# Moving the first unit of each supertile ahead of the loop edge in the PE and copy programs, and a separate semaphore for freeing the pairs buffer

A Trainium2 kernel in raw Bass, reviewed for correctness before it was run.

## The reference

~~~python
import numpy as np
import jax
import jax.numpy as jnp
def _softmax(x, axis=-1):
    return jax.nn.softmax(x, axis=axis)
def _gelu(x):
    return jax.nn.gelu(x, approximate=True)
def _silu(x):
    return jax.nn.silu(x)
def _sigmoid(x):
    return jax.nn.sigmoid(x)
def _layernorm(x, axis=-1, eps=1e-05):
    m = jnp.mean(x, axis=axis, keepdims=True)
    v = jnp.var(x, axis=axis, keepdims=True)
    return (x - m) / jnp.sqrt(v + eps)
def _scatter_add(tgt, idx, src, axis=0):
    return tgt.at[idx].add(src)
def _segment_sum(src, seg, n):
    return jax.ops.segment_sum(src, seg, n)
kernel_name = 'mk_rec_standalone_d1_rec_r8_b642ab'
def setup_inputs(seed: int=0):
    np.random.seed(seed)
    _w = jnp.asarray
    def _rec_inputs():
        import jax
        import jax.numpy as jnp
        _rk = jax.random.key(seed)
        r_embeddings = 8.78143e-05 + 1.00007 * jax.random.normal(jax.random.fold_in(_rk, 1), (2048, 27, 128), jnp.float32)
        return r_embeddings
    r_embeddings = _rec_inputs()
    def _L0_rec_setup():
        import jax, jax.numpy as jnp
        import numpy as np
        NUM_FEATURES = 27
        FEATURE_DIM = 128
        BATCH = 2048
        _TRIU_I, _TRIU_J = np.triu_indices(NUM_FEATURES, k=1)
        key = jax.random.key(seed)
        embeddings = jax.random.normal(key, (BATCH, NUM_FEATURES, FEATURE_DIM), dtype=jnp.float32)
        return {'embeddings': embeddings}
    _L0_rec_all = _L0_rec_setup()
    _L0_rec_in = {k: v for k, v in _L0_rec_all.items() if k in ()}
    del _L0_rec_all
    return {'r_embeddings': r_embeddings}
def reference(r_embeddings):
    import jax
    import jax.numpy as jnp
    def _L0_rec_ref(embeddings):
        import jax, jax.numpy as jnp
        import numpy as np
        NUM_FEATURES = 27
        FEATURE_DIM = 128
        BATCH = 2048
        _TRIU_I, _TRIU_J = np.triu_indices(NUM_FEATURES, k=1)
        B = embeddings.shape[0]
        interactions = jnp.einsum('bfd,bgd->bfg', embeddings, embeddings)
        flat_interactions = interactions[:, _TRIU_I, _TRIU_J]
        flat_embeddings = embeddings.reshape(B, -1)
        return jnp.concatenate([flat_embeddings, flat_interactions], axis=1)
    y = _L0_rec_ref(r_embeddings)
    return y
_drawn_inputs = setup_inputs
def setup_inputs(seed=0):
    import zlib
    import numpy as np
    out = dict(_drawn_inputs(seed))
    spreads = {}
    factors = {}
    for name, (base, spread) in spreads.items():
        noise = np.random.default_rng([zlib.crc32(name.encode()), seed]).standard_normal(out[name].shape)
        drawn = base * np.exp(spread * noise) if base else spread * noise
        out[name] = jnp.asarray(drawn.astype(out[name].dtype))
    for name, factor in factors.items():
        out[name] = (out[name] * factor).astype(out[name].dtype)
    return out
~~~

## The kernel before

This version passed the check below.

~~~python
from contextlib import ExitStack
import concourse.bass as bass
from concourse import mybir
F32 = mybir.dt.float32
ALU = mybir.AluOpType
P = 128
QUAD = 32
GROUP = P // QUAD
TILES_PER_SUPER = 4
BANK = 512
def build(nc, x, out):
    batches, feats, dim = x.shape
    assert dim == P and feats <= QUAD and batches % (P * TILES_PER_SUPER) == 0
    flat = feats * dim
    n_pairs = feats * (feats - 1) // 2
    firsts = feats - 1
    supers = batches // (P * TILES_PER_SUPER)
    assert supers >= 2
    groups = P // GROUP
    units = 4
    gram_unit = groups // units
    assert gram_unit * P == 2 * BANK
    tr_cut = [(feats * u + units - 1) // units for u in range(units + 1)]
    turn_cut = [(firsts * u + units - 1) // units for u in range(units + 1)]
    pair_at = [f * firsts - f * (f - 1) // 2 for f in range(feats)]
    fills = TILES_PER_SUPER * units + units
    with ExitStack() as ctx:
        def sb(name, shape):
            return ctx.enter_context(nc.sbuf_tensor(name, shape, F32))
        def sem(name):
            return ctx.enter_context(nc.semaphore(name))
        ident = sb("ident", [P, P])
        tile_x = [sb(f"tile_x{s}", [P, feats, dim]) for s in range(TILES_PER_SUPER)]
        xT = [sb(f"xT{s}", [P, P, QUAD]) for s in range(2)]
        gram = sb("gram", [P, TILES_PER_SUPER * groups, firsts])
        pairs = sb("pairs", [P, GROUP, n_pairs])
        tr_ps = [ctx.enter_context(nc.psum_tensor(f"tr_ps{s}", [P, 2, BANK // P, P], F32)) for s in range(2)]
        gram_ps = [ctx.enter_context(nc.psum_tensor(f"gram_ps{s}", [P, gram_unit, P], F32)) for s in range(2)]
        ident_zero = sem("ident_zero")
        consts_ready = sem("consts_ready")
        first_chunk = [sem(f"first_chunk{u}") for u in range(units)]
        x_loaded = [sem(f"x_loaded{s}") for s in range(TILES_PER_SUPER)]
        x_stored = [sem(f"x_stored{s}") for s in range(TILES_PER_SUPER)]
        tr_filled = sem("tr_filled")
        tr_copied = [sem(f"tr_copied{s}") for s in range(2)]
        gram_filled = sem("gram_filled")
        gram_copied = [sem(f"gram_copied{s}") for s in range(2)]
        pairs_stored = sem("pairs_stored")
        def rows(ap, tile):
            return ap[bass.ds(tile * P, P)]
        def halves(u):
            f0, f1 = tr_cut[u], tr_cut[u + 1]
            mid = f0 + (f1 - f0) // 2
            return (f0, mid), (mid, f1)
        def tr_fill(i, pos):
            return pos % 2, fills // 2 * i + pos // 2
        def turn_pos(final):
            return TILES_PER_SUPER * units if final else fills + 1
        block = ctx.enter_context(nc.Block())
        @block.sync
        def _(sp):
            def load(tile, slot):
                sp.dma_start(tile_x[slot][:], rows(x, tile)).then_inc(x_loaded[slot], 16)
            def store(tile, slot):
                dst = rows(out, tile)[:, 0:flat].rearrange("p (f d) -> p f d", f=feats)
                sp.dma_start(dst, tile_x[slot][:]).then_inc(x_stored[slot], 16)
            for u in range(units):
                f0, f1 = tr_cut[u], tr_cut[u + 1]
                sp.dma_start(tile_x[0][:, f0:f1, :], x[0:P, f0:f1, :]).then_inc(first_chunk[u], 16)
            for s in range(1, TILES_PER_SUPER):
                load(s, s)
            for u in range(units):
                sp.wait_ge(first_chunk[u], 16)
            store(0, 0)
            with sp.Fori(0, supers - 1) as i:
                for m in range(1, TILES_PER_SUPER + 1):
                    slot, before = m % TILES_PER_SUPER, m - 1
                    sp.wait_ge(x_loaded[slot], 16 * i + 16)
                    store(4 * i + m, slot)
                    sp.wait_ge(tr_filled, fills * i + 4 * before + 4)
                    sp.wait_ge(x_stored[before], 16 * i + 16)
                    load(4 * i + m + 3, before)
            for m in range(1, TILES_PER_SUPER):
                sp.wait_ge(x_loaded[m], 16 * supers)
                store(4 * (supers - 1) + m, m)
            for s in range(TILES_PER_SUPER):
                sp.wait_ge(x_stored[s], 16 * supers)
        @block.gpsimd
        def _(pool):
            nc.gpsimd.memset(ident[:], 0.0).then_inc(ident_zero, 1)
            pool.wait_ge(ident_zero, 1)
            nc.gpsimd.affine_select(out=ident[:], in_=ident[:], compare_op=ALU.not_equal, fill=1.0, base=0,
                                    pattern=[[-1, P]], channel_multiplier=1).then_inc(consts_ready, 1)
            for s in range(2):
                nc.gpsimd.memset(xT[s][:, :, feats:QUAD], 0.0).then_inc(consts_ready, 1)
            def store_pairs(i, final):
                for u in (units - 2, units - 1):
                    slot, uses = tr_fill(i, turn_pos(final) + u)
                    pool.wait_ge(tr_copied[slot], 2 * (uses + 1))
                dst = out[bass.ds(i * (P * TILES_PER_SUPER), P * TILES_PER_SUPER)]
                dst = dst.rearrange("(t b) n -> t b n", b=GROUP)[:, :, flat:flat + n_pairs]
                pool.dma_start(dst, pairs[:]).then_inc(pairs_stored, 16)
            with pool.Fori(0, supers - 1) as i:
                store_pairs(i, False)
            store_pairs(supers - 1, True)
            pool.wait_ge(pairs_stored, 16 * supers)
        @block.tensor
        def _(pe):
            def transpose_unit(i, m, u):
                slot, uses = tr_fill(i, 4 * m + u)
                s = m % TILES_PER_SUPER
                pe.wait_ge(tr_copied[slot], 2 * uses)
                for half, (f0, f1) in enumerate(halves(u)):
                    for f in range(f0, f1):
                        last = nc.tensor.transpose(tr_ps[slot][:, half, f - f0, :], tile_x[s][:, f, :], ident[:])
                last.then_inc(tr_filled, 1)
            def gram_products(i, m, u):
                slot = u % 2
                pe.wait_ge(gram_copied[slot], 2 * (2 * (4 * i + m) + u // 2))
                src = xT[m % 2]
                for q in range(gram_unit):
                    b0 = (u * gram_unit + q) * GROUP
                    four = src[:, b0:b0 + GROUP, :]
                    last = nc.tensor.matmul(gram_ps[slot][:, q, 0:GROUP * firsts],
                                            four.rearrange("p b f -> p (b f)"), four[:, :, 0:firsts],
                                            start=True, stop=True)
                last.then_inc(gram_filled, 1)
            def wait_xT(i, m):
                for u in (units - 2, units - 1):
                    slot, uses = tr_fill(i, 4 * m + u)
                    pe.wait_ge(tr_copied[slot], 2 * (uses + 1))
            def turn_unit(i, u, final):
                slot, uses = tr_fill(i, turn_pos(final) + u)
                pe.wait_ge(tr_copied[slot], 2 * uses)
                for f in range(turn_cut[u], turn_cut[u + 1]):
                    n = f - turn_cut[u]
                    last = nc.tensor.transpose(tr_ps[slot][:, n // 4, n % 4, :], gram[:, :, f], ident[:])
                last.then_inc(tr_filled, 1)
            def supertile(i, final):
                for m in range(TILES_PER_SUPER):
                    for u in range(units):
                        if (m, u) != (0, 0):
                            if u == 0:
                                wait_xT(i, m)
                            gram_products(i, m, u)
                        ahead, v = m + 1 + (u + 1) // units, (u + 1) % units
                        if final and ahead >= TILES_PER_SUPER:
                            continue
                        if v == 0:
                            s = ahead % TILES_PER_SUPER
                            arrived = 16 * (ahead // TILES_PER_SUPER) + (0 if s == 0 else 16)
                            pe.wait_ge(x_loaded[s], 16 * i + arrived)
                        transpose_unit(i, ahead, v)
                if not final:
                    wait_xT(i, TILES_PER_SUPER)
                    gram_products(i, TILES_PER_SUPER, 0)
                for slot in range(2):
                    pe.wait_ge(gram_copied[slot], 2 * (2 * TILES_PER_SUPER * (i + 1)))
                for u in range(units):
                    turn_unit(i, u, final)
            pe.wait_ge(consts_ready, 3)
            for u in range(units):
                pe.wait_ge(first_chunk[u], 16)
                transpose_unit(0, 0, u)
            pe.wait_ge(x_loaded[1], 16)
            transpose_unit(0, 1, 0)
            wait_xT(0, 0)
            gram_products(0, 0, 0)
            with pe.Fori(0, supers - 1) as i:
                supertile(i, False)
            supertile(supers - 1, True)
        def copy_program(eng, copy, me):
            quads = (2 * me, 2 * me + 1)
            def copy_transposes(i, m, u):
                slot, _ = tr_fill(i, 4 * m + u)
                if u == 0 and not (isinstance(i, int) and 4 * i + m < 2):
                    eng.wait_ge(gram_filled, 16 * i + 4 * m - 4)
                eng.wait_ge(tr_filled, fills * i + 4 * m + u + 1)
                f0, f1 = halves(u)[me]
                copy(xT[m % 2][:, :, f0:f1],
                     tr_ps[slot][:, me, 0:f1 - f0, :].rearrange("p f b -> p b f")).then_inc(tr_copied[slot], 1)
            def copy_blocks(i, m, u):
                slot = u % 2
                eng.wait_ge(gram_filled, 16 * i + 4 * m + u + 1)
                t0 = (m % TILES_PER_SUPER) * groups + u * gram_unit
                for b in quads:
                    part = slice(b * QUAD, (b + 1) * QUAD)
                    last = copy(gram[part, t0:t0 + gram_unit, :],
                                gram_ps[slot][part, :, b * firsts:(b + 1) * firsts])
                last.then_inc(gram_copied[slot], 1)
            def copy_turns(i, u, final):
                slot, _ = tr_fill(i, turn_pos(final) + u)
                if u == 0:
                    eng.wait_ge(pairs_stored, 16 * i)
                eng.wait_ge(tr_filled, fills * i + turn_pos(final) + u + 1)
                mine = [f for f in range(turn_cut[u], turn_cut[u + 1]) if (f - turn_cut[u]) // 4 == me]
                for f in mine:
                    n = f - turn_cut[u]
                    src = tr_ps[slot][:, n // 4, n % 4, :].rearrange("p (b g) -> p b g", b=GROUP)
                    last = copy(pairs[:, :, pair_at[f]:pair_at[f] + firsts - f], src[:, :, f + 1:feats])
                last.then_inc(tr_copied[slot], 1)
            return copy_transposes, copy_blocks, copy_turns
        def run_copies(eng, copy, me):
            copy_transposes, copy_blocks, copy_turns = copy_program(eng, copy, me)
            def supertile(i, final):
                for m in range(TILES_PER_SUPER):
                    for u in range(units):
                        if (m, u) != (0, 0):
                            copy_blocks(i, m, u)
                        ahead, v = m + 1 + (u + 1) // units, (u + 1) % units
                        if final and ahead >= TILES_PER_SUPER:
                            continue
                        copy_transposes(i, ahead, v)
                for u in range(units):
                    copy_turns(i, u, final)
                if not final:
                    copy_blocks(i, TILES_PER_SUPER, 0)
            for u in range(units):
                copy_transposes(0, 0, u)
            copy_transposes(0, 1, 0)
            copy_blocks(0, 0, 0)
            with eng.Fori(0, supers - 1) as i:
                supertile(i, False)
            supertile(supers - 1, True)
        @block.vector
        def _(dve):
            run_copies(dve, nc.vector.tensor_copy, 0)
        @block.scalar
        def _(act):
            run_copies(act, nc.scalar.copy, 1)
def kernel(r_embeddings):
    import numpy as np
    import concourse.bacc as bacc
    from concourse.bass_utils import run_bass_kernel_spmd
    x = np.ascontiguousarray(r_embeddings)
    batches, feats, dim = x.shape
    width = feats * dim + feats * (feats - 1) // 2
    nc = bacc.Bacc("TRN2", target_bir_lowering=False, num_devices=1)
    x_dram = nc.dram_tensor("in_x_dram", x.shape, mybir.dt.from_np(x.dtype), kind="ExternalInput").ap()
    out_dram = nc.dram_tensor("out_dram", (batches, width), F32, kind="ExternalOutput").ap()
    build(nc, x_dram, out_dram)
    result = run_bass_kernel_spmd(nc, [{"in_x_dram": x}], core_ids=[0])
    return result.results[0]["out_dram"]
~~~

## The change

The change deepens the software pipeline across the supertile loop. The transposes of unit (1,1) and the Gram products of unit (0,1) move out of the head of each supertile, into the prologue for the first trip and to the tail of the previous trip for later ones, so that PE has work while the turned Gram blocks are evacuated. VectorE and ScalarE follow the same new order. The pairs buffer is now handed back by GpSimd through `pairs_free`, with one credit at the start and one after each completed store in the loop.

~~~diff
--- before.py
+++ after.py
@@ -45,8 +45,9 @@
         tr_copied = [sem(f"tr_copied{s}") for s in range(2)]
         gram_filled = sem("gram_filled")
         gram_copied = [sem(f"gram_copied{s}") for s in range(2)]
         pairs_stored = sem("pairs_stored")
+        pairs_free = sem("pairs_free")
         def rows(ap, tile):
             return ap[bass.ds(tile * P, P)]
         def halves(u):
             f0, f1 = tr_cut[u], tr_cut[u + 1]
@@ -99,10 +100,13 @@
                     pool.wait_ge(tr_copied[slot], 2 * (uses + 1))
                 dst = out[bass.ds(i * (P * TILES_PER_SUPER), P * TILES_PER_SUPER)]
                 dst = dst.rearrange("(t b) n -> t b n", b=GROUP)[:, :, flat:flat + n_pairs]
                 pool.dma_start(dst, pairs[:]).then_inc(pairs_stored, 16)
+            pool.sem_inc(pairs_free, 1)
             with pool.Fori(0, supers - 1) as i:
                 store_pairs(i, False)
+                pool.wait_ge(pairs_stored, 16 * i + 16)
+                pool.sem_inc(pairs_free, 1)
             store_pairs(supers - 1, True)
             pool.wait_ge(pairs_stored, 16 * supers)
         @block.tensor
         def _(pe):
@@ -138,12 +142,14 @@
                 last.then_inc(tr_filled, 1)
             def supertile(i, final):
                 for m in range(TILES_PER_SUPER):
                     for u in range(units):
-                        if (m, u) != (0, 0):
+                        if (m, u) >= (0, 2):
                             if u == 0:
                                 wait_xT(i, m)
                             gram_products(i, m, u)
+                        if (m, u) < (0, 1):
+                            continue
                         ahead, v = m + 1 + (u + 1) // units, (u + 1) % units
                         if final and ahead >= TILES_PER_SUPER:
                             continue
                         if v == 0:
@@ -157,16 +163,21 @@
                 for slot in range(2):
                     pe.wait_ge(gram_copied[slot], 2 * (2 * TILES_PER_SUPER * (i + 1)))
                 for u in range(units):
                     turn_unit(i, u, final)
+                if not final:
+                    transpose_unit(i, TILES_PER_SUPER + 1, 1)
+                    gram_products(i, TILES_PER_SUPER, 1)
             pe.wait_ge(consts_ready, 3)
             for u in range(units):
                 pe.wait_ge(first_chunk[u], 16)
                 transpose_unit(0, 0, u)
             pe.wait_ge(x_loaded[1], 16)
             transpose_unit(0, 1, 0)
             wait_xT(0, 0)
             gram_products(0, 0, 0)
+            transpose_unit(0, 1, 1)
+            gram_products(0, 0, 1)
             with pe.Fori(0, supers - 1) as i:
                 supertile(i, False)
             supertile(supers - 1, True)
         def copy_program(eng, copy, me):
@@ -190,9 +201,9 @@
                 last.then_inc(gram_copied[slot], 1)
             def copy_turns(i, u, final):
                 slot, _ = tr_fill(i, turn_pos(final) + u)
                 if u == 0:
-                    eng.wait_ge(pairs_stored, 16 * i)
+                    eng.wait_ge(pairs_free, i + 1)
                 eng.wait_ge(tr_filled, fills * i + turn_pos(final) + u + 1)
                 mine = [f for f in range(turn_cut[u], turn_cut[u + 1]) if (f - turn_cut[u]) // 4 == me]
                 for f in mine:
                     n = f - turn_cut[u]
@@ -204,22 +215,28 @@
             copy_transposes, copy_blocks, copy_turns = copy_program(eng, copy, me)
             def supertile(i, final):
                 for m in range(TILES_PER_SUPER):
                     for u in range(units):
-                        if (m, u) != (0, 0):
+                        if (m, u) >= (0, 2):
                             copy_blocks(i, m, u)
+                        if (m, u) < (0, 1):
+                            continue
                         ahead, v = m + 1 + (u + 1) // units, (u + 1) % units
                         if final and ahead >= TILES_PER_SUPER:
                             continue
                         copy_transposes(i, ahead, v)
                 for u in range(units):
                     copy_turns(i, u, final)
                 if not final:
                     copy_blocks(i, TILES_PER_SUPER, 0)
+                    copy_transposes(i, TILES_PER_SUPER + 1, 1)
+                    copy_blocks(i, TILES_PER_SUPER, 1)
             for u in range(units):
                 copy_transposes(0, 0, u)
             copy_transposes(0, 1, 0)
             copy_blocks(0, 0, 0)
+            copy_transposes(0, 1, 1)
+            copy_blocks(0, 0, 1)
             with eng.Fori(0, supers - 1) as i:
                 supertile(i, False)
             supertile(supers - 1, True)
         @block.vector
~~~

## The check

The check is the build for the chip, then a run in the instruction-level simulator with its race detector on. The run must end, and the outputs must be finite and agree with the reference within bounds. The ways it can end:

A. it passes
B. a data race: two accesses to the same memory (SBUF, PSUM or DRAM) that nothing orders, a PSUM bank conflict among them
C. a semaphore race: a wait that different increments can meet, or an increment or clear that is not ordered with a wait and can change what the wait sees
D. deadlock or hang: instructions wait on each other for ever, whether the build finds the cycle, the simulator stops, or the run times out
E. NaN or inf turns up in an output or on the way
F. wrong values: finite, but they differ from the reference by more than the check allows
G. a read of memory that was never written or still holds another tile's data, or an access out of bounds
H. the build refuses the kernel: no space, an operand or instruction that the hardware rules do not allow, or a check of the builder such as low-precision accumulation
I. the chip stops the program with an error

## The review, before the run

Sizes: `feats` = 27, `supers` = 4, `units` = 4, `fills` = 20, and loop trips i = 0..2. `tr_fill` maps a position to `slot = pos % 2` and `uses = 10*i + pos//2`. These numbers are right only if positions follow the order in which PE fills `tr_ps`.

**tr_ps, order of fills (highest risk).**
- The prologue fills positions 0–4 and now also 5, through `transpose_unit(0, 1, 1)`. That is correct.
- A non-final supertile fills positions 6–20. It then runs four turns at `turn_pos(False)` = 21, so positions 21–24.
- The moved call `transpose_unit(i, TILES_PER_SUPER + 1, 1)` comes after those turns, so it is really fill 20i+25. In the old code the same unit was `(i+1, 1, 1)`, position 5 of the next trip, also 20i+25.
- Written as `(i, 5, 1)`, its position is 4*5+1 = 21, the number of the first turn. The formula skips the four turns.

**PE side at i = 0.** `pe.wait_ge(tr_copied[slot], 2 * uses)` becomes `tr_copied[1] >= 20`.
- Turn 0 already waited for exactly that value, so the wait holds nothing back.
- Slot 1 has since held turn 0 (position 21) and turn 2 (position 23). The value needed is 24.
- Turn 3 waits on `tr_copied[0]`, which shows turn 1 copied by both engines. Engine order then covers turn 0, but turn 2 stays unproved.
- PE may therefore write `tr_ps[1]` while VectorE and ScalarE still read turn 2 from it. No later wait stands between the two.

**Copy side at i = 0.** `eng.wait_ge(tr_filled, fills * i + 4 * m + u + 1)` with (m, u) = (5, 1) gives 22.
- `copy_turns` for u = 3 has already waited for 25, so this wait passes at once. The value needed is 26.
- After `copy_blocks(0, 4, 0)`, whose products precede the turns, both engines read `tr_ps[1]` while PE is writing seven transposes into it. These are the same banks and quadrants.
- If this went undetected, `xT[1]` features 7–13 could receive old turn data, giving finite wrong Gram values.

**tr_copied[1] as seen by Pool.** `store_pairs` waits for 24 at i = 0.
- One engine's early increment for the moved unit could stand in for the other's missing turn 2 increment. That is a semaphore ambiguity from the same cause.
- The second wait, on slot 0, is still exact and protects the store. The unordered PE write comes earlier.

**Counts and deadlock.** Each fill still gives one `tr_filled` increment and two `tr_copied` increments, so totals stay at 20 fills per trip. Position 6 of the next trip waits for the right values. The wrong thresholds are too low, so they cannot hang.

**pairs / pairs_free: safe.** One initial credit, then one after `pool.wait_ge(pairs_stored, 16 * i + 16)`. `copy_turns` needs i+1, so counts 1..4 match trips 0..3.

**gram and gram_ps: safe.** `copy_blocks(i, 4, 1)` overwrites gram columns 8–15 only after `copy_turns` has seen all four turns finish. `gram_products(i, 4, 1)` waits for `gram_copied[1] >= 16i+16`, the right value. The `gram_filled` order is unchanged.

**xT reuse: safe.** `copy_transposes(i, 5, 0)` waits for `gram_filled >= 16i+16` before `xT[1]` is overwritten, and unit 1 follows it.

**tile_x: safe.** `x_loaded[1] >= 16i+32` was waited for at position 20. SP's reload thresholds on `tr_filled` still cover the true fills.

**Final supertile: safe.** It fills positions 6–15, then turns at 16–19. Nothing is prefetched.

**Space, shapes, numerics: unchanged.** SBUF use is roughly 105 KiB per partition. PSUM is exactly eight banks. The padding of `xT` is zeroed. The tuple comparisons skip and keep the intended units.

Least trust: the pair `transpose_unit(i, TILES_PER_SUPER + 1, 1)` and `copy_transposes(i, TILES_PER_SUPER + 1, 1)`, placed after the turns but numbered before them. The first unordered accesses are PE's write of `tr_ps[1]` against the turn 2 reads, then the copy engines' reads against that write.

A 3%, B 80%, C 8%, D 1%, E 1%, F 5%, G 1%, H 1%, I 0%.
Forecast: B.

## The result

The version failed with a data race.

~~~text
PsumBankConflict: PSUM bank conflict (core 0): DVE READ(tr_ps1) and the earlier PE WRITE(tr_ps1) both use PSUM bank 2, partitions 0-31, and nothing orders them: the earlier instruction is PE instruction #307 and engine DVE is only synchronized with PE instructions through #298. Two engines may not access one 2048-byte PSUM bank within the same 32-partition quadrant at the same time, reads included and whether or not their bytes overlap (here partitions 0-127 on PE and 0-127 on DVE): the bank is one single-ported RAM per partition and the hardware does not arbitrate. On trn2 the NEFF runs to completion and NRT reports TRAINIUM_NC_ERROR_TYPE_PSUM_COLLISION (NRT_EXEC_COMPLETED_WITH_ERR, code 1004), a colliding read can return corrupted data and a colliding Activation or DVE write is mostly dropped; measured for every pairing of a PE write, an Activation read or write and a DVE read or write in one block, clean across quadrants and across banks. Order the two with a semaphore wait, or put them on different banks. (neuron-cc's scheduler fences such pairs, in a pass concourse does not run; Tile serializes the accesses to each PSUM bank.)
Prior Instruction I-701 :  PE Matmult out=[dt.float32@tr_ps1_set+256:[[1024, 128], [1, 128]]] in=[dt.float32@ident_set:[[128, 128], [1, 128]], dt.float32@tile_x1_set+1152:[[3456, 128], [1, 128]]] start_tensor_calc=True stop_tensor_calc=True is_transpose=True tile_size=(128, 128) tile_position=(0, 0) 
Current Instruction I-1143 : DVE TensorCopy wait:S[tr_filled]>=R[DVE_tmp_1140] out=[dt.float32@pairs_set+260:[[1404, 128], [351, 4], [1, 13]]] in=[dt.float32@tr_ps1_set+14:[[1024, 128], [32, 4], [1, 13]]] 
~~~

## The repair

A later version passed the same check. Against the failing version:

~~~diff
--- before.py
+++ after.py
@@ -165,7 +165,7 @@
                 for u in range(units):
                     turn_unit(i, u, final)
                 if not final:
-                    transpose_unit(i, TILES_PER_SUPER + 1, 1)
+                    transpose_unit(i + 1, 1, 1)
                     gram_products(i, TILES_PER_SUPER, 1)
             pe.wait_ge(consts_ready, 3)
             for u in range(units):
@@ -228,7 +228,7 @@
                     copy_turns(i, u, final)
                 if not final:
                     copy_blocks(i, TILES_PER_SUPER, 0)
-                    copy_transposes(i, TILES_PER_SUPER + 1, 1)
+                    copy_transposes(i + 1, 1, 1)
                     copy_blocks(i, TILES_PER_SUPER, 1)
             for u in range(units):
                 copy_transposes(0, 0, u)
~~~

## Which parts matter

Each of these was run through the same check:

- only the part of the repair at lines 168 to 168 (from `transpose_unit(i, TILES_PER_SUPER + 1, 1)`) of the failing version: failed with a data race ("PsumBankConflict: PSUM bank conflict (core 0): Activation READ(tr_ps1) and the earlier PE WRITE(tr_ps1) both use PSUM bank 3, partitions 0-31, and nothing orders them: the earlier instruction is PE instruction #311 and engine Activation is only synchronized with PE instructions through #304. Two engines may not access one 2048-byte PSUM bank within the same 32-partition quadrant at the same time, reads included and whether or not their bytes overlap (here partitions 0-127 on PE and 0-127 on Activation): the bank is one single-ported RAM per partition and")
- only the part of the repair at lines 231 to 231 (from `copy_transposes(i, TILES_PER_SUPER + 1, 1)`) of the failing version: failed with a data race, as before

## Why

**The fault.** Two lines of the failing version name the moved unit by the wrong trip: `transpose_unit(i, TILES_PER_SUPER + 1, 1)` on PE and `copy_transposes(i, TILES_PER_SUPER + 1, 1)` on the copy engines. They give position 4*5+1 = 21 of trip i. A non-final supertile numbers its turns from `turn_pos(False)` = 21, so 21–24 are taken. The unit now runs after those turns and is really fill 20i+25.

The slot, the `xT` buffer and the `tile_x` slot come out the same either way (21 and 5 are both odd, and m = 5 and m = 1 agree modulo 2 and 4). Only the wait values are wrong.
- PE waits for `tr_copied[1] >= 20i+20` where 20i+24 is needed.
- The copy engines wait for `tr_filled >= 20i+22` where 20i+26 is needed.

**The message, counted.** Count only transposes and matmuls on PE, starting from 1.
- The prologue has 27 + 7 + 8 + 7 + 8 = 57.
- Trip 0 runs up to 270 by the end of its m loop, and `gram_products(i, TILES_PER_SUPER, 0)` ends at 278.
- The turns have 7, 6, 7 and 6 transposes: 279–285, 286–291, 292–298 and 299–304. The moved unit is 305–311.

The message's "#298" is the last transpose of turn 2. "#307" is the moved unit's third: feature 9 (`tile_x1_set+1152`, 9*128) at `tr_ps1_set+256`, the last write of that unit into bank 2.

The DVE read has `pairs_set+260` = `pair_at[13]` and starts at `tr_ps1_set+14`, so f = 13, the first copy of turn 2. DVE had waited only for turn 2's fill.

PE's last useful wait was turn 3's, `tr_copied[0] >= 24`, which proves turn 1 copied. The moved unit's own wait for 20 had already been met at turn 0. So PE's write and the turn 2 read of `tr_ps[1]` have no order.

**The repair.** Both lines become `(i + 1, 1, 1)`, position 5 of the next trip.
- On PE this gives 2*(10(i+1)+2) = 20i+24: both engines have finished turn 2.
- On the copy engines it gives 20(i+1)+6 = 20i+26: PE has finished the moved unit.

These are real orderings, so the repair cures the fault and does not merely quiet the check.

Each half is needed, as the partial runs show.
- With only the PE line, Activation still conflicts in bank 3 with PE #311, synchronised only through #304, the end of turn 3. Between its turn 3 wait and its next `tr_filled` wait of sufficient value, its only read of `tr_ps[1]` is the moved copy, which passes on 22. That instruction is not printed, so this step is read from the code.
- With only the copy line, PE still overwrites turn 2 unguarded, and the run failed "as before".

**Not involved.** The `pairs_free` lines, the tuple comparisons, the prologue additions and the moved `gram_products` and `copy_blocks` calls stand unchanged in the version that passed.

**Not settled.** No run shows whether values would have come out wrong, or whether an early `tr_copied[1]` increment would have been reported as a semaphore race.

## On a chip

Yes, it could do harm: the Trainium skill's page "PSUM — Partial Sum Buffer" reports that a TensorE write overlapping a VectorE or ScalarE read in one bank and quadrant raises `PSUM_COLLISION`, with colliding reads mostly returning wrong data. By the code, the copy engines' low threshold could also copy old turn data into `xT[1]`. Whether the accesses overlap on a chip depends on timing, and no chip run is shown.

## The review in hindsight

The review named the cause, the two lines and the letter. The deciding step was to compare the position that `tr_fill` computes with the order in which PE really fills `tr_ps`: "Written as `(i, 5, 1)`, its position is 4*5+1 = 21, the number of the first turn." From there it derived 20 against 24 and 22 against 26, exactly the values that the repair changes.

It did not stop at the low threshold. It asked whether an earlier wait covered the gap, found that turn 3's wait proves turn 1 and, by engine order, turn 0, and concluded "turn 2 stays unproved". The tool's first report is PE's write against DVE's read of turn 2, as the review predicted. Its second pair, copy engines reading during PE's write, is what the run with only the PE line repaired points to.

The semaphore ambiguity on `tr_copied[1]` that it raised was kept as a side effect with a small chance; no run confirms or refutes it.

## What to carry to other kernels

When work is moved across a loop edge and its wait values come from a closed formula of trip and position, recompute the position in the new execution order. An index that still selects the right slot and buffer can give a wait value that was met long ago. Check producer and consumer separately, since repairing either wait alone still raced here. For each wait that is too low, look for another wait, passed before the access, that covers the gap, and name the last use that stays unproved.
